# A change to a kernel

A Trainium2 kernel in Tile. Each change is traced through the code before it is run; then its result is given, and at the end why.

## The kernel

This version passes the check below. Parts that the changes do not touch are left out, as marked.

~~~python
import math
from contextlib import ExitStack
import concourse.bass as bass
import concourse.tile as tile
from concourse import mybir
from concourse.masks import make_identity
from concourse._compat import with_exitstack
F32 = mybir.dt.float32
BF16 = mybir.dt.bfloat16
I32 = mybir.dt.int32
AF = mybir.ActivationFunctionType
ALU = mybir.AluOpType
AX = mybir.AxisListType
PSUM = bass.MemoryType.PSUM
DRAM = bass.MemoryType.DRAM
P = 128
H = 4
D = 32
BAND = 16
EPS = 1e-5
NEG = -1e38
NT = 4
GA = 8
GB = 16
RUN = 32
SAFE = 30.0
LARGE = 1e20
EXP_SET = "natural_log_exp_and_others"
class Consts:
    pass
def load_constants(ctx, tc, x, t_wiT, t_woT, f_wiT, f_woT, w1T, w2T, cols, rows):
    nc = tc.nc
    B, T, FB, C = x.shape
    k = Consts()
    k.NI = w1T.shape[1] // P
    const = ctx.enter_context(tc.tile_pool(name="const", bufs=1))
    k.const = const
    k.cols = const.tile([P, 16], F32, name="cols_sb")
    nc.sync.dma_start(k.cols, cols)
    k.rows = const.tile([P, 3, C], F32, name="rows_sb")
    for i in range(3):
        nc.sync.dma_start(k.rows[:, i, :], rows[i : i + 1, :].partition_broadcast(P).squeeze(1))
    def weight(src, n, name):
        t = const.tile([P, n], F32, name=name)
        nc.scalar.dma_start(t, src)
        return t
    k.wiT = (weight(t_wiT, 3 * C, "t_wiT_sb"), weight(f_wiT, 3 * C, "f_wiT_sb"))
    k.woT = (weight(t_woT, C, "t_woT_sb"), weight(f_woT, C, "f_woT_sb"))
    k.w1T = weight(w1T, k.NI * P, "w1T_sb")
    k.w2T = const.tile([P, k.NI, C], F32, name="w2T_sb")
    nc.scalar.dma_start(k.w2T, w2T.rearrange("(j p) c -> p j c", p=P))
    k.ident = const.tile([P, P], F32, name="ident")
    make_identity(nc, k.ident)
    k.mhalf = const.tile([P, NT], F32, name="mhalf")
    nc.vector.memset(k.mhalf, -0.5)
    dram = ctx.enter_context(tc.tile_pool(name="dram", bufs=1, space=DRAM))
    k.x1 = [dram.tile([T, FB, C], F32, name=f"x1_{b}") for b in range(B)]
    return k
def shifted_path(tc, k, x, out):
    nc = tc.nc
    B, T, FB, C = x.shape
    NI = k.NI
    NC_T = T // P
    scale = 1.0 / math.sqrt(D)
    with ExitStack() as ctx:
        gconst = ctx.enter_context(tc.tile_pool(name="gconst", bufs=1))
        xpool = ctx.enter_context(tc.tile_pool(name="gx", bufs=3))
        work = ctx.enter_context(tc.tile_pool(name="gwork", bufs=3))
        small = ctx.enter_context(tc.tile_pool(name="gsmall", bufs=6))
        ps_s = ctx.enter_context(tc.tile_pool(name="gps_s", bufs=2, space=PSUM))
        ps = ctx.enter_context(tc.tile_pool(name="gps", bufs=4, space=PSUM))
        ident_b = gconst.tile([P, P], BF16, name="ident_b")
        nc.vector.tensor_copy(ident_b, k.ident)
        mask_t = gconst.tile([P, 3, P], BF16, name="mask_t")
        nc.gpsimd.memset(mask_t, 0.0)
# ... lines 76 to 80 left out
        mask_f = gconst.tile([P, NT, P], BF16, name="mask_f")
# ... lines 82 to 88 left out
        for i in (2, 7):
            t = gconst.tile([P, 1], F32, name=f"bqs{i}")
            nc.vector.tensor_scalar_mul(t, k.cols[:, i : i + 1], scale)
            bqs.append(t)
        def col(i):
            return k.cols[:, i : i + 1]
        def norm_transposed(src, w_col, b_col):
            stats = small.tile([P, NT, 6], F32, name="stats")
            mv = small.tile([P, NT, 2], F32, name="mv")
            for i in range(NT):
                nc.vector.bn_stats(stats[:, i, :], src(i))
                nc.vector.bn_aggr(mv[:, i, :], stats[:, i, :])
            rstd = small.tile([P, NT], F32, name="rstd")
            nc.gpsimd.tensor_scalar(rstd, mv[:, :, 1], EPS, None, ALU.add)
            nc.gpsimd.tensor_tensor(rstd, rstd, k.mhalf, ALU.pow)
            xh = work.tile([P, NT, C], F32, name="xh")
            xp = ps.tile([P, NT * P], F32, name="xp", tag="ps")
# ... lines 106 to 110 left out
            xnT = work.tile([P, NT * P], F32, name="xnT")
            nc.scalar.activation(xnT, xp, AF.Identity, bias=col(b_col), scale=col(w_col))
            return xnT
        def attention(src, dst, which, banks, mask, exp_after):
# ... lines 115 to 117 left out
            qp = ps.tile([P, NT * P], F32, name="qp", tag="ps")
            nc.tensor.matmul(qp, wi[:, 0:C], xnT, start=True, stop=True)
            qT = work.tile([P, NT * P], F32, name="qT")
            nc.scalar.activation(qT, qp, AF.Identity, bias=bqs[which], scale=scale)
            kp = ps.tile([P, NT * P], F32, name="kp", tag="ps")
            nc.tensor.matmul(kp, wi[:, C : 2 * C], xnT, start=True, stop=True)
            kT = work.tile([P, NT * P], F32, name="kT")
            nc.scalar.activation(kT, kp, AF.Identity, bias=col(c0 + 3), scale=1.0)
            vp = ps.tile([P, NT, C], F32, name="vp", tag="ps")
# ... lines 127 to 130 left out
            v = work.tile([P, NT, C], F32, name="v")
            nc.vector.tensor_copy(v, vp)
            pT = {}
            for bi, (rows_, _) in enumerate(banks):
                nb = sum(len(ks) for _, _, ks in rows_)
                nr = len(rows_)
                for hp in range(H // 2):
                    sp = ps_s.tile([P, 2, 512], F32, name="sp")
# ... lines 139 to 152 left out
                    nmax = small.tile([P, 2, nr], F32, name="nmax")
# ... lines 154 to 164 left out
                    p = work.tile([P, 2, nb * P], F32, name="p", tag="p")
                    rsum = small.tile([P, 2, nr], F32, name="rsum")
# ... lines 167 to 191 left out
                    for j in range(2):
                        tp = ps.tile([P, 512], F32, name="tp", tag="ps")
# ... lines 194 to 197 left out
                        t = work.tile([P, nb * P], F32, name="pT", tag="pT", bufs=6)
# ... lines 199 to 203 left out
            op = ps.tile([P, NT * P], F32, name="op", tag="ps")
# ... lines 205 to 214 left out
            oT = work.tile([P, NT * P], F32, name="oT")
            nc.scalar.activation(oT, op, AF.Identity, bias=col(c0 + 4), scale=1.0)
            yp = ps.tile([P, NT, C], F32, name="yp", tag="ps")
# ... lines 218 to 222 left out
        def order_act(ins, after):
            if after is not None:
                tc.add_manual_dep(
                    ins.ins, after.name,
                    mybir.DependencyInfo(mybir.DependencyClass.NoSync, mybir.DependencyReason.DATA),
                    reason="activation tables",
                )
# ... lines 230 to 234 left out
        for b in range(B):
            xv = x[b].rearrange("(o p) f c -> p o f c", p=P)
            x1v = k.x1[b].rearrange("(o p) f c -> p o f c", p=P)
            for f0 in range(0, FB, GA):
                xt = xpool.tile([P, GA, NC_T, C], F32, name="xt", tag="x")
                for o in range(NC_T):
                    nc.sync.dma_start(xt[:, :, o, :], xv[:, o, f0 : f0 + GA, :])
                for g in range(0, GA, seq_per):
                    cur = xt[:, g : g + seq_per].rearrange("p f o c -> p (f o) c")
                    rd = work.tile([P, NT, C], F32, name="rd")
# ... lines 245 to 254 left out
        for b in range(B):
            x1v = k.x1[b].rearrange("t f c -> f t c")
            outv = out[b].rearrange("t f c -> f t c")
            for t0 in range(0, T, GB):
                xt = xpool.tile([P, GB, C], F32, name="xb", tag="x")
                nc.sync.dma_start(xt, x1v[:, t0 : t0 + GB, :])
                x2 = xpool.tile([P, GB, C], F32, name="x2", tag="x2", bufs=2)
# ... lines 262 to 270 left out
                for g in range(0, GB, NT):
                    cur = x2[:, g : g + NT, :]
                    xnT = norm_transposed(lambda i: cur[:, i, :], 10, 11)
                    hT = work.tile([P, NI, NT * P], F32, name="hT", bufs=2)
                    for j in range(NI):
                        hp_ = ps.tile([P, NT * P], F32, name="hp", tag="ps")
# ... lines 277 to 280 left out
                    res = work.tile([P, NT, C], F32, name="res")
                    nc.gpsimd.tensor_tensor(
                        res, cur, k.rows[:, 2:3, :].to_broadcast([P, NT, C]), ALU.add
                    )
                    zp = ps.tile([P, NT, C], F32, name="zp", tag="ps")
                    for i in range(NT):
                        for j in range(NI):
                            nc.tensor.matmul(
                                zp[:, i], hT[:, j, i * P : (i + 1) * P], k.w2T[:, j, :],
                                start=(j == 0), stop=(j == NI - 1),
                            )
                    nc.vector.tensor_tensor(res, zp, res, ALU.add)
                    nc.sync.dma_start(outv[:, t0 + g : t0 + g + NT, :], res)
def fold(tc, k):
    nc = tc.nc
    const = k.const
    C = P
    scale = 1.0 / math.sqrt(D)
    def col(i):
        return k.cols[:, i : i + 1]
    k.ones = const.tile([P, P], F32, name="ones")
    nc.vector.memset(k.ones, 1.0)
    k.wf, k.wn, k.bq, k.orow = [], [], [], []
    tests = const.tile([P, 6], F32, name="tests")
    with tc.tile_pool(name="foldp", bufs=2) as fp, tc.tile_pool(name="foldps", bufs=1, space=PSUM) as pp:
        for a in range(2):
            c0 = 5 * a
            wi, wo = k.wiT[a], k.woT[a]
            bp = pp.tile([P, 2], F32, name="bp")
            nc.tensor.matmul(bp[:, 0:1], wi[:, 0:C], col(c0 + 1), start=True, stop=True)
            nc.tensor.matmul(bp[:, 1:2], wi[:, 2 * C : 3 * C], col(c0 + 1), start=True, stop=True)
            bq = const.tile([P, 1], F32, name=f"bq{a}")
            nc.vector.tensor_scalar(bq, bp[:, 0:1], col(c0 + 2), scale, ALU.add, ALU.mult)
            bv = fp.tile([P, 1], F32, name="bv")
            nc.vector.tensor_tensor(bv, bp[:, 1:2], col(c0 + 4), ALU.add)
            wf = const.tile([P, 3 * C], F32, name=f"wf{a}")
            nc.vector.tensor_scalar(wf[:, 0:C], wi[:, 0:C], col(c0), scale, ALU.mult, ALU.mult)
            nc.vector.tensor_scalar(wf[:, C : 3 * C], wi[:, C : 3 * C], col(c0), None, ALU.mult)
            wn = const.tile([P, C], F32, name=f"wn{a}")
            nc.vector.tensor_scalar(wn, wo, -1.0, None, ALU.mult)
            bvb = fp.tile([P, P], F32, name="bvb")
            nc.vector.tensor_scalar(bvb, k.ones, bv, None, ALU.mult)
            op = pp.tile([P, C], F32, name="op")
            nc.tensor.matmul(op, bvb, wo, start=True, stop=True)
            orow = const.tile([P, C], F32, name=f"orow{a}")
            nc.vector.tensor_tensor(orow, op, k.rows[:, a, :], ALU.add)
            brp = pp.tile([1, P], F32, name="brp")
            nc.tensor.matmul(brp, bq, k.ident, start=True, stop=True)
            br = fp.tile([1, P], F32, name="br")
            nc.vector.tensor_copy(br, brp)
            gq = pp.tile([P, P], F32, name="gq")
            nc.tensor.matmul(gq, wf[:, 0:C], wf[:, 0:C], start=True, stop=False)
            nc.tensor.matmul(gq, br, br, start=False, stop=True)
            gk = pp.tile([P, P], F32, name="gk")
            nc.tensor.matmul(gk, wf[:, C : 2 * C], wf[:, C : 2 * C], start=True, stop=True)
            gs = fp.tile([P, P], F32, name="gs")
            nc.vector.tensor_copy(gs, gq)
            nc.vector.tensor_tensor(gs, gk, gs, ALU.mult)
            for h in range(H):
                r = slice(h * D, (h + 1) * D)
                nc.vector.tensor_reduce(tests[r, 3 * a : 3 * a + 1], gs[r, r], AX.X, ALU.add)
            for j, w in ((1, wf[:, 2 * C : 3 * C]), (2, wo)):
                sq = fp.tile([P, P], F32, name="sq")
                nc.vector.tensor_tensor(sq, w, w, ALU.mult)
                nc.vector.tensor_reduce(tests[:, 3 * a + j : 3 * a + j + 1], sq, AX.X, ALU.add)
            k.wf.append(wf)
            k.wn.append(wn)
            k.bq.append(bq)
            k.orow.append(orow)
        b1p = pp.tile([P, k.NI], F32, name="b1p")
# ... lines 351 to 354 left out
        k.b1 = const.tile([P, k.NI], F32, name="b1")
        nc.vector.tensor_tensor(k.b1, b1p, k.cols[:, 12 : 12 + k.NI], ALU.add)
        k.w1f = const.tile([P, k.NI * P], F32, name="w1f")
        nc.vector.tensor_scalar(k.w1f, k.w1T, col(10), None, ALU.mult)
        tp = pp.tile([P, 6], F32, name="tp")
        nc.tensor.matmul(tp, k.ones, tests, start=True, stop=True)
        ok = fp.tile([P, 6], F32, name="ok")
        for a in range(2):
            nc.vector.tensor_scalar(
                ok[:, 3 * a : 3 * a + 1], tp[:, 3 * a : 3 * a + 1], SAFE * SAFE / (C * (C + 1)), None, ALU.is_le
            )
            nc.vector.tensor_scalar(
                ok[:, 3 * a + 1 : 3 * a + 3], tp[:, 3 * a + 1 : 3 * a + 3], LARGE, None, ALU.is_le
            )
        allok = fp.tile([P, 1], F32, name="allok")
        nc.vector.tensor_reduce(allok, ok, AX.X, ALU.min)
        flag = const.tile([P, 1], I32, name="flag")
        nc.vector.tensor_copy(flag, allok)
    return nc.values_load(flag[0:1, 0:1], min_val=0, max_val=1)
class Group:
    def __init__(self, path, src, dst, before=None, store=None):
        self.path, self.src, self.dst = path, src, dst
        self.before, self.store = before, store
    def load(self):
        if self.before is not None:
            self.before()
    def bias(self):
        pass
    def statistics(self):
        path, vector = self.path, self.path.vector
        self.mv = path.small.tile([P, NT, 2], F32, name="mv")
        stats = path.small.tile([P, NT, 6], F32, name="stats")
        for i in range(NT):
            vector.bn_stats(stats[:, i, :], self.src()[:, i, :])
        for i in range(NT):
            vector.bn_aggr(self.mv[:, i, :], stats[:, i, :])
    def root(self):
        path, gpsimd = self.path, self.path.gpsimd
        self.rstd = path.small.tile([P, NT], F32, name="rstd")
        gpsimd.tensor_scalar(self.rstd, self.mv[:, :, 1], EPS, None, ALU.add)
        gpsimd.tensor_tensor(self.rstd, self.rstd, path.k.mhalf, ALU.pow)
    def normalize(self):
        path, vector = self.path, self.path.vector
        self.xh = path.work.tile([P, NT, P], F32, name="xh", bufs=4)
        for i in range(NT):
            vector.tensor_scalar(
                self.xh[:, i, :], self.src()[:, i, :], self.mv[:, i, 0:1], self.rstd[:, i : i + 1],
                ALU.subtract, ALU.mult,
            )
    def transpose(self):
        path = self.path
        self.xp = path.bank([P, NT * P], "xp")
        for i in range(NT):
            path.tensor.transpose(self.xp[:, i * P : (i + 1) * P], self.xh[:, i, :], path.k.ident)
    def take_transposed(self):
        path = self.path
        self.xnT = path.work.tile([P, NT * P], F32, name="xnT")
        path.scalar.copy(self.xnT, self.xp)
    def first_half(self):
        pass
    def first_function(self):
        pass
    def first_mask(self):
        pass
    def second_half(self):
        pass
    def second_function(self):
        pass
    def second_mask(self):
        pass
    def last_sum(self):
        pass
    def queries_keys(self):
        pass
    def take_query(self):
        pass
    def take_key(self):
        pass
    def values(self):
        pass
    def take_values(self):
        pass
    def weigh(self):
        pass
    def invert(self):
        pass
    def divide(self):
        pass
    def output(self):
        pass
    def finish(self):
        pass
class Attention(Group):
    which = None
    def bias(self):
        self.dst_tile()
        self.path.gpsimd.tensor_tensor(
            self.dst(), self.src(), self.path.k.orow[self.which].unsqueeze(1).to_broadcast([P, NT, P]), ALU.add
        )
    def dst_tile(self):
        pass
    def queries_keys(self):
        path = self.path
        wf = path.k.wf[self.which]
        self.qp = path.bank([P, NT * P], "qp")
        path.tensor.matmul(self.qp, wf[:, 0:P], self.xnT, start=True, stop=True)
        self.kp = path.bank([P, NT * P], "kp")
        path.tensor.matmul(self.kp, wf[:, P : 2 * P], self.xnT, start=True, stop=True)
    def take_query(self):
        path = self.path
        self.qT = path.work.tile([P, NT * P], F32, name="qT")
        path.scalar.activation(self.qT, self.qp, AF.Identity, bias=path.k.bq[self.which], scale=1.0)
    def take_key(self):
        path = self.path
        self.kT = path.work.tile([P, NT * P], F32, name="kT")
        path.vector.tensor_copy(self.kT, self.kp)
    def values(self):
        path = self.path
        wv = path.k.wf[self.which][:, 2 * P : 3 * P]
        self.vp = path.bank([P, NT, P], "vp")
        for i in range(NT):
            path.tensor.matmul(self.vp[:, i], self.xnT[:, i * P : (i + 1) * P], wv, start=True, stop=True)
    def take_values(self):
        path = self.path
        self.v = path.work.tile([P, NT, P], F32, name="v")
        path.scalar.copy(self.v, self.vp)
    def invert(self):
        path = self.path
        ln = path.work.tile([P, NT * P], F32, name="ln", bufs=2)
        path.scalar.activation(ln, self.rp, AF.Ln)
        self.r0 = path.work.tile([P, NT * P], F32, name="r0", bufs=2)
        path.scalar.activation(self.r0, ln, AF.Exp, scale=-1.0)
    def divide(self):
        path, vector = self.path, self.path.vector
        t = path.work.tile([P, NT * P], F32, name="t", bufs=2)
        vector.tensor_tensor(t, self.rp, self.r0, ALU.mult)
        u = path.work.tile([P, NT * P], F32, name="u", bufs=2)
        vector.tensor_tensor(u, self.op, self.r0, ALU.mult)
        self.oT = path.work.tile([P, NT * P], F32, name="oT", bufs=2)
        vector.scalar_tensor_tensor(self.oT, t, 2.0, u, ALU.subtract, ALU.mult)
    def output(self):
        path = self.path
        self.yp = path.bank([P, NT, P], "yp")
        for i in range(NT):
            path.tensor.matmul(
                self.yp[:, i], self.oT[:, i * P : (i + 1) * P], path.k.wn[self.which], start=True, stop=True
            )
    def finish(self):
        self.path.vector.tensor_tensor(self.dst(), self.yp, self.dst(), ALU.add)
        if self.store is not None:
            self.store(self.dst())
def rows_of(h):
    return slice(h * D, (h + 1) * D)
class OverTime(Attention):
    which = 0
    W = 3 * P
    def dst_tile(self):
        rd = self.path.work.tile([P, NT, P], F32, name="rd", bufs=5)
        self.dst = lambda: rd
    def scores(self, s):
        path = self.path
        W, a = self.W, 2 * s * P
        self.sp = [path.bank([P, W], "sp") for h in range(H)]
        for h in range(H):
            r = rows_of(h)
            path.tensor.matmul(
                self.sp[h][:, 0 : 2 * P], self.kT[r, a : a + P], self.qT[r, a : a + 2 * P], start=True, stop=True
            )
        for h in range(H):
            r = rows_of(h)
            path.tensor.matmul(
                self.sp[h][:, 2 * P : W], self.kT[r, a + P : a + 2 * P], self.qT[r, a + P : a + 2 * P],
                start=True, stop=True,
            )
    def weights(self, s):
        path = self.path
        for h in range(H):
            path.scalar.activation(self.p[:, s, h, 0 : self.W], self.sp[h], AF.Exp)
    def mask(self, s):
        path = self.path
        for n in (2, 0):
            blk = self.block(s, n)
            path.gpsimd.affine_select(
                out=blk, in_=blk, compare_op=ALU.is_ge, fill=path.zero, base=0,
                pattern=[[0, H], [1, P]], channel_multiplier=-1,
            )
    def block(self, s, n):
        return self.p[:, s, :, n * P : (n + 1) * P]
    def add(self, engine, s):
        engine.tensor_tensor(self.block(s, 3), self.block(s, 1), self.block(s, 2), ALU.add)
    def first_half(self):
        self.p = self.path.work.tile([P, 2, H, self.W + P], F32, name="pt", tag="p", bufs=2)
        self.scores(0)
    def first_function(self):
        self.weights(0)
    def first_mask(self):
        self.mask(0)
        self.add(self.path.gpsimd, 0)
    def second_half(self):
        self.scores(1)
    def second_function(self):
        self.weights(1)
    def second_mask(self):
        self.mask(1)
    def last_sum(self):
        self.add(self.path.vector, 1)
    def weigh(self):
        path = self.path
        p, v, W = self.p, self.v, self.W
        rp = path.bank([P, 2, 2 * P], "rp")
        sums = p.rearrange("p s h (n q) -> p s h n q", q=P)[:, :, :, 0:4:3, :]
        for h in range(H):
            path.tensor.matmul(rp[rows_of(h), :, :], path.k.ones[:, 0:D], sums[:, :, h], start=True, stop=True)
        op = path.bank([P, 2, 2 * P], "op")
        for s in range(2):
            for h in range(H):
                r = rows_of(h)
                path.tensor.matmul(op[r, s, :], v[:, 2 * s, r], p[:, s, h, 0 : 2 * P], start=True, stop=False)
            for h in range(H):
                r = rows_of(h)
                path.tensor.matmul(
                    op[r, s, P : 2 * P], v[:, 2 * s + 1, r], p[:, s, h, 2 * P : W], start=False, stop=True
                )
        self.op = op.rearrange("p s q -> p (s q)")
        self.rp = rp.rearrange("p s q -> p (s q)")
class OverBands(Attention):
    which = 1
    by_vector = 1
    def scores(self, heads):
        path = self.path
        self.sp = {h: path.bank([P, NT * P], "sp") for h in heads}
        for i in range(NT):
            c = slice(i * P, (i + 1) * P)
            for h in heads:
                r = rows_of(h)
                path.tensor.matmul(self.sp[h][:, c], self.kT[r, c], self.qT[r, c], start=True, stop=True)
    def first_function(self):
        for h in range(H):
            self.path.scalar.activation(self.p[:, h].rearrange("p i q -> p (i q)"), self.sp[h], AF.Exp)
    def first_mask(self):
        path = self.path
        for h in range(H - self.by_vector):
            blk = self.p[:, h]
            for s in (1, -1):
                path.gpsimd.affine_select(
                    out=blk, in_=blk, compare_op=ALU.is_ge, fill=path.zero, base=BAND,
                    pattern=[[0, NT], [-s, P]], channel_multiplier=s,
                )
    def second_mask(self):
        path = self.path
        for h in range(H - self.by_vector, H):
            blk = self.p[:, h]
            path.vector.tensor_tensor(blk, blk, path.band.unsqueeze(1).to_broadcast([P, NT, P]), ALU.mult)
    def take_key(self):
        path = self.path
        self.kT = path.work.tile([P, NT * P], F32, name="kT")
        path.scalar.copy(self.kT, self.kp)
    def first_half(self):
        self.p = self.path.work.tile([P, H, NT, P], F32, name="pf", tag="p", bufs=2)
        self.scores(range(H))
    def weigh(self):
        path = self.path
        self.rp = path.bank([P, NT * P], "rp")
        for h in range(H):
            path.tensor.matmul(
                self.rp[rows_of(h), :], path.k.ones[:, 0:D], self.p[:, h].rearrange("p i q -> p (i q)"),
                start=True, stop=True,
            )
        self.op = path.bank([P, NT * P], "op")
        for i in range(NT):
            c = slice(i * P, (i + 1) * P)
            for h in range(H):
                r = rows_of(h)
                path.tensor.matmul(self.op[r, c], self.v[:, i, r], self.p[:, h, i, :], start=True, stop=True)
class FeedForward(Group):
    def bias(self):
        path = self.path
        self.res = path.work.tile([P, NT, P], F32, name="res")
        path.gpsimd.tensor_tensor(
            self.res, self.src(), path.k.rows[:, 2:3, :].to_broadcast([P, NT, P]), ALU.add
        )
    def hidden(self, js):
        path = self.path
        for j in js:
            self.hp[j] = path.bank([P, NT * P], "hp")
            path.tensor.matmul(self.hp[j], path.k.w1f[:, j * P : (j + 1) * P], self.xnT, start=True, stop=True)
    def gelus(self, js):
        path = self.path
        for j in js:
            path.scalar.activation(self.hT[:, j, :], self.hp[j], AF.Gelu, bias=path.k.b1[:, j : j + 1], scale=1.0)
    def first_half(self):
        self.hp = {}
        self.hT = self.path.work.tile([P, self.path.k.NI, NT * P], F32, name="hT")
        self.hidden((0, 1))
    def first_function(self):
        self.gelus((0, 1))
    def second_half(self):
        self.hidden((2, 3))
    def second_function(self):
        self.gelus((2, 3))
    def weigh(self):
        path, NI = self.path, self.path.k.NI
        self.zp = path.bank([P, NT, P], "zp")
        for i in range(NT):
            for j in range(NI):
                path.tensor.matmul(
                    self.zp[:, i], self.hT[:, j, i * P : (i + 1) * P], path.k.w2T[:, j, :],
                    start=(j == 0), stop=(j == NI - 1),
                )
    def divide(self):
        self.path.vector.tensor_tensor(self.res, self.zp, self.res, ALU.add)
        self.store(self.res)
class InOrder:
    def __init__(self, tc, engine):
        self.tc, self.engine = tc, engine
    def __getattr__(self, name):
        emit = getattr(self.engine, name)
        def pinned(*args, **kwargs):
            return self.tc.keep_in_program_order(emit(*args, **kwargs))
        return pinned
class BoundedPath:
    def __init__(self, ctx, tc, k):
        self.tc, self.nc, self.k = tc, tc.nc, k
        self.xpool = ctx.enter_context(tc.tile_pool(name="xpool", bufs=3))
        self.work = ctx.enter_context(tc.tile_pool(name="work", bufs=3))
        self.small = ctx.enter_context(tc.tile_pool(name="small", bufs=6))
        self.ps = ctx.enter_context(tc.tile_pool(name="ps", bufs=8, space=PSUM))
        self.tensor, self.vector = InOrder(tc, tc.nc.tensor), InOrder(tc, tc.nc.vector)
        self.scalar, self.gpsimd = InOrder(tc, tc.nc.scalar), InOrder(tc, tc.nc.gpsimd)
        self.zero = 0.0
        once = ctx.enter_context(tc.tile_pool(name="once", bufs=1))
        self.band = once.tile([P, P], F32, name="band")
        tc.nc.gpsimd.memset(self.band, 1.0)
        for s in (1, -1):
            tc.nc.gpsimd.affine_select(
                out=self.band, in_=self.band, compare_op=ALU.is_ge, fill=0.0, base=BAND,
                pattern=[[-s, P]], channel_multiplier=s,
            )
    def bank(self, shape, name):
        return self.ps.tile(shape, F32, name=name, tag="ps")
    def groups(self, x, out):
        nc, k = self.nc, self.k
        B, T, FB, C = x.shape
        NC_T = T // P
        S = NT // NC_T
        for b in range(B):
            xv = x[b].rearrange("(o p) f c -> p o f c", p=P)
            x1v = k.x1[b].rearrange("(o p) f c -> p o f c", p=P)
            for f0 in range(0, FB, GA):
                held = {}
                def load(f0=f0, xv=xv, held=held):
                    held["x"] = self.xpool.tile([P, GA, NC_T, C], F32, name="xt", tag="x")
                    for o in range(NC_T):
                        nc.sync.dma_start(held["x"][:, :, o, :], xv[:, o, f0 : f0 + GA, :])
                for g in range(0, GA, S):
                    def src(g=g, held=held):
                        return held["x"][:, g : g + S].rearrange("p f o c -> p (f o) c")
                    def store(t, f=f0 + g, x1v=x1v):
                        for o in range(NC_T):
                            nc.sync.dma_start(
                                x1v[:, o, f : f + S, :],
                                t.rearrange("p (f o) c -> p f o c", o=NC_T)[:, :, o, :],
                            )
                    yield OverTime(self, src, None, load if g == 0 else None, store)
        for b in range(B):
            x1v = k.x1[b].rearrange("t f c -> f t c")
            outv = out[b].rearrange("t f c -> f t c")
            for r0 in range(0, T, RUN):
                run = []
                for t0 in range(r0, r0 + RUN, GB):
                    held = {}
                    def load(t0=t0, x1v=x1v, held=held):
                        held["x"] = self.xpool.tile([P, GB, C], F32, name="xb", tag="x")
                        nc.sync.dma_start(held["x"], x1v[:, t0 : t0 + GB, :])
                        held["x2"] = self.xpool.tile([P, GB, C], F32, name="x2", tag="x2", bufs=2 * RUN // GB)
                    def part(name, g, held=held):
                        return lambda: held[name][:, g : g + NT, :]
                    def store(t, g, outv=outv):
                        nc.sync.dma_start(outv[:, g : g + NT, :], t)
                    run += [(t0 + g, part("x", g), part("x2", g), None if g else load, store) for g in range(0, GB, NT)]
                for i, (_, x_, x2, load, _) in enumerate(run):
                    g = OverBands(self, x_, x2, load)
                    if i == len(run) - 1:
                        g.by_vector = 2
                    yield g
                for g, _, x2, _, store in run:
                    yield FeedForward(self, x2, None, None, lambda t, g=g, store=store: store(t, g))
    def run(self, x, out):
        groups = list(self.groups(x, out))
        def do(n, *names):
            if 0 <= n < len(groups):
                for name in names:
                    getattr(groups[n], name)()
        def at(n, kind):
            return 0 <= n < len(groups) and isinstance(groups[n], kind)
        self.scalar.preload_act_table_set(EXP_SET)
        for n in range(-10, len(groups) + 2):
            feeds = [at(n - 2 + i, FeedForward) for i in range(5)]
            bands = [at(n - 2 + i, OverBands) for i in range(5)]
            do(n + 10, "load")
            do(n + 3, "statistics")
            if bands[2] and feeds[1]:
                self.scalar.preload_act_table_set(EXP_SET)
            do(n, "first_half", "first_function", "first_mask")
            do(n + 2, "normalize")
            do(n + 3, "root")
            if bands[2]:
                do(n, "second_mask")
            if feeds[2] and feeds[3]:
                do(n + 1, "transpose", "take_transposed")
            do(n - 1, "weigh")
            if not feeds[1]:
                do(n - 1, "invert")
            if bands[2]:
                do(n - 2, "output", "finish")
            do(n - 1, "divide")
            if feeds[3] and not feeds[2]:
                do(n + 1, "transpose", "take_transposed")
            do(n, "second_half", "second_function")
            if not bands[2]:
                do(n, "second_mask", "bias")
                if at(n + RUN // NT, OverBands):
                    do(n + RUN // NT, "bias")
                do(n - 2, "output", "finish")
            do(n + 1, "queries_keys", "take_query", "take_key", "values", "take_values")
            do(n, "last_sum")
            if at(n + 2, Attention):
                do(n + 2, "transpose", "take_transposed")
def bounded_path(tc, k, x, out):
    with ExitStack() as ctx:
        BoundedPath(ctx, tc, k).run(x, out)
@with_exitstack
def conv_seq_kernel(
    ctx: ExitStack,
    tc: tile.TileContext,
    x: bass.AP,
# ... lines 791 to 796 left out
    cols: bass.AP,
    rows: bass.AP,
    out: bass.AP,
):
    k = load_constants(ctx, tc, x, t_wiT, t_woT, f_wiT, f_woT, w1T, w2T, cols, rows)
    bounded = fold(tc, k)
    with tc.If(bounded > 0) as cmp:
# ... lines 804 to 806 left out
def kernel(**inputs):
    import numpy as np
    import concourse.bacc as bacc
    from concourse.bass_utils import run_bass_kernel_spmd
    a = {k.removeprefix("L0_conv_"): np.asarray(v) for k, v in inputs.items()}
    C = a["x"].shape[-1]
    columns = []
    for k in ("t", "f"):
        columns += [a[f"ln_{k}_w"], a[f"ln_{k}_b"], *a[f"{k}_bi"].reshape(3, C)]
    columns += [a["ln_n_w"], a["ln_n_b"], *a["b1"].reshape(-1, C)]
    arrays = {
        "x": a["x"],
# ... lines 819 to 824 left out
        "cols": np.stack(columns, axis=1),
        "rows": np.stack([a["t_bo"], a["f_bo"], a["b2"]]),
    }
    arrays = {f"in_{k}": np.ascontiguousarray(v) for k, v in arrays.items()}
    nc = bacc.Bacc("TRN2", target_bir_lowering=False, num_devices=1)
    args = [
        nc.dram_tensor(k, v.shape, mybir.dt.from_np(v.dtype), kind="ExternalInput").ap()
        for k, v in arrays.items()
    ]
    args.append(nc.dram_tensor("out", a["x"].shape, F32, kind="ExternalOutput").ap())
    with tile.TileContext(nc, schedule_with_timeline_sim=True) as tc:
        conv_seq_kernel(tc, *args)
    r = run_bass_kernel_spmd(nc, [arrays], core_ids=[0])
    return r.results[0]["out"]
~~~

## The check

Each version is built for the chip and then run in the instruction-level simulator with its race detector on. The run must end, and the outputs must be finite and agree with the reference within bounds. A version can fail by a data race, a semaphore race, a deadlock, NaN or inf, wrong values, a read of memory that it has not written, or a refusal by the build. The simulator fills memory that was never written with NaN and refuses most reads of bytes that still belong to an earlier tile. Tile gives a tile its slot at its first write; tiles of one tag take their slots in the order in which the code first writes them, while other ready work may be reordered; a deadlock over slots is found when the kernel is built.

## Change 1, to the kernel above

~~~diff
--- before.py
+++ after.py
@@ -1,5 +1,6 @@
 import math
 from contextlib import ExitStack
+from functools import partial
 import concourse.bass as bass
 import concourse.tile as tile
 from concourse import mybir
@@ -371,6 +372,10 @@
         flag = const.tile([P, 1], I32, name="flag")
         nc.vector.tensor_copy(flag, allok)
     return nc.values_load(flag[0:1, 0:1], min_val=0, max_val=1)
+def by_rows(t):
+    return t.rearrange("p (t i q) -> p i t q", i=NT, q=D)
+def by_tile(t):
+    return t.rearrange("p (i t q) -> p i t q", i=NT, q=D)
 class Group:
     def __init__(self, path, src, dst, before=None, store=None):
         self.path, self.src, self.dst = path, src, dst
@@ -395,21 +400,25 @@
         gpsimd.tensor_tensor(self.rstd, self.rstd, path.k.mhalf, ALU.pow)
     def normalize(self):
         path, vector = self.path, self.path.vector
-        self.xh = path.work.tile([P, NT, P], F32, name="xh", bufs=4)
+        self.xh = path.work.tile([P, NT, P], F32, name="xh", bufs=2)
         for i in range(NT):
             vector.tensor_scalar(
                 self.xh[:, i, :], self.src()[:, i, :], self.mv[:, i, 0:1], self.rstd[:, i : i + 1],
                 ALU.subtract, ALU.mult,
             )
-    def transpose(self):
-        path = self.path
-        self.xp = path.bank([P, NT * P], "xp")
+    def turn(self):
+        path = self.path
+        z = path.work.tile([P, H, P], F32, name="z", bufs=2)
+        path.vector.transpose(
+            z.rearrange("p c (t q) -> p c t q", q=D), self.xh.rearrange("p t (c q) -> p c t q", q=D)
+        )
+        self.turned = path.dram.tile([H, D, NT, P], F32, name="turned")
         for i in range(NT):
-            path.tensor.transpose(self.xp[:, i * P : (i + 1) * P], self.xh[:, i, :], path.k.ident)
-    def take_transposed(self):
+            path.nc.sync.dma_start(self.turned[:, :, i, :].rearrange("c a x -> a c x"), z[rows_of(i)])
+    def fetch(self):
         path = self.path
         self.xnT = path.work.tile([P, NT * P], F32, name="xnT")
-        path.scalar.copy(self.xnT, self.xp)
+        path.nc.sync.dma_start(self.xnT, self.turned.rearrange("c a i x -> (c a) (i x)"))
     def first_half(self):
         pass
     def first_function(self):
@@ -447,12 +456,9 @@
 class Attention(Group):
     which = None
     def bias(self):
-        self.dst_tile()
         self.path.gpsimd.tensor_tensor(
             self.dst(), self.src(), self.path.k.orow[self.which].unsqueeze(1).to_broadcast([P, NT, P]), ALU.add
         )
-    def dst_tile(self):
-        pass
     def queries_keys(self):
         path = self.path
         wf = path.k.wf[self.which]
@@ -467,7 +473,7 @@
     def take_key(self):
         path = self.path
         self.kT = path.work.tile([P, NT * P], F32, name="kT")
-        path.vector.tensor_copy(self.kT, self.kp)
+        path.scalar.copy(self.kT, self.kp)
     def values(self):
         path = self.path
         wv = path.k.wf[self.which][:, 2 * P : 3 * P]
@@ -487,9 +493,9 @@
     def divide(self):
         path, vector = self.path, self.path.vector
         t = path.work.tile([P, NT * P], F32, name="t", bufs=2)
-        vector.tensor_tensor(t, self.rp, self.r0, ALU.mult)
+        vector.tensor_tensor(by_rows(t), by_tile(self.rp), by_tile(self.r0), ALU.mult)
         u = path.work.tile([P, NT * P], F32, name="u", bufs=2)
-        vector.tensor_tensor(u, self.op, self.r0, ALU.mult)
+        vector.tensor_tensor(by_rows(u), by_tile(self.op), by_tile(self.r0), ALU.mult)
         self.oT = path.work.tile([P, NT * P], F32, name="oT", bufs=2)
         vector.scalar_tensor_tensor(self.oT, t, 2.0, u, ALU.subtract, ALU.mult)
     def output(self):
@@ -502,15 +508,12 @@
     def finish(self):
         self.path.vector.tensor_tensor(self.dst(), self.yp, self.dst(), ALU.add)
         if self.store is not None:
-            self.store(self.dst())
+            self.store()
 def rows_of(h):
     return slice(h * D, (h + 1) * D)
 class OverTime(Attention):
     which = 0
     W = 3 * P
-    def dst_tile(self):
-        rd = self.path.work.tile([P, NT, P], F32, name="rd", bufs=5)
-        self.dst = lambda: rd
     def scores(self, s):
         path = self.path
         W, a = self.W, 2 * s * P
@@ -605,10 +608,6 @@
         for h in range(H - self.by_vector, H):
             blk = self.p[:, h]
             path.vector.tensor_tensor(blk, blk, path.band.unsqueeze(1).to_broadcast([P, NT, P]), ALU.mult)
-    def take_key(self):
-        path = self.path
-        self.kT = path.work.tile([P, NT * P], F32, name="kT")
-        path.scalar.copy(self.kT, self.kp)
     def first_half(self):
         self.p = self.path.work.tile([P, H, NT, P], F32, name="pf", tag="p", bufs=2)
         self.scores(range(H))
@@ -629,9 +628,8 @@
 class FeedForward(Group):
     def bias(self):
         path = self.path
-        self.res = path.work.tile([P, NT, P], F32, name="res")
         path.gpsimd.tensor_tensor(
-            self.res, self.src(), path.k.rows[:, 2:3, :].to_broadcast([P, NT, P]), ALU.add
+            self.dst(), self.src(), path.k.rows[:, 2:3, :].to_broadcast([P, NT, P]), ALU.add
         )
     def hidden(self, js):
         path = self.path
@@ -641,7 +639,10 @@
     def gelus(self, js):
         path = self.path
         for j in js:
-            path.scalar.activation(self.hT[:, j, :], self.hp[j], AF.Gelu, bias=path.k.b1[:, j : j + 1], scale=1.0)
+            path.scalar.activation(
+                by_rows(self.hT[:, j, :]), by_tile(self.hp[j]), AF.Gelu,
+                bias=path.k.b1[:, j : j + 1], scale=1.0,
+            )
     def first_half(self):
         self.hp = {}
         self.hT = self.path.work.tile([P, self.path.k.NI, NT * P], F32, name="hT")
@@ -662,8 +663,8 @@
                     start=(j == 0), stop=(j == NI - 1),
                 )
     def divide(self):
-        self.path.vector.tensor_tensor(self.res, self.zp, self.res, ALU.add)
-        self.store(self.res)
+        self.path.vector.tensor_tensor(self.dst(), self.zp, self.dst(), ALU.add)
+        self.store()
 class InOrder:
     def __init__(self, tc, engine):
         self.tc, self.engine = tc, engine
@@ -681,6 +682,7 @@
         self.ps = ctx.enter_context(tc.tile_pool(name="ps", bufs=8, space=PSUM))
         self.tensor, self.vector = InOrder(tc, tc.nc.tensor), InOrder(tc, tc.nc.vector)
         self.scalar, self.gpsimd = InOrder(tc, tc.nc.scalar), InOrder(tc, tc.nc.gpsimd)
+        self.dram = ctx.enter_context(tc.tile_pool(name="turns", bufs=3, space=DRAM))
         self.zero = 0.0
         once = ctx.enter_context(tc.tile_pool(name="once", bufs=1))
         self.band = once.tile([P, P], F32, name="band")
@@ -692,53 +694,69 @@
             )
     def bank(self, shape, name):
         return self.ps.tile(shape, F32, name=name, tag="ps")
+    @staticmethod
+    def of_times(ap, i, f):
+        o = ap.shape[0] // P
+        return ap.rearrange("(o t q) f c -> o q t f c", o=o, q=D)[i % o][:, :, f]
+    @staticmethod
+    def of_bands(ap, a, n):
+        return ap[a : a + n].rearrange("t (m q) c -> q (t m) c", q=D)
+    def quad(self, held, name, bufs):
+        held[name] = self.xpool.tile([P, NT, NT, P], F32, name=name, tag=name, bufs=bufs)
     def groups(self, x, out):
         nc, k = self.nc, self.k
         B, T, FB, C = x.shape
         NC_T = T // P
-        S = NT // NC_T
         for b in range(B):
-            xv = x[b].rearrange("(o p) f c -> p o f c", p=P)
-            x1v = k.x1[b].rearrange("(o p) f c -> p o f c", p=P)
             for f0 in range(0, FB, GA):
                 held = {}
-                def load(f0=f0, xv=xv, held=held):
-                    held["x"] = self.xpool.tile([P, GA, NC_T, C], F32, name="xt", tag="x")
-                    for o in range(NC_T):
-                        nc.sync.dma_start(held["x"][:, :, o, :], xv[:, o, f0 : f0 + GA, :])
-                for g in range(0, GA, S):
-                    def src(g=g, held=held):
-                        return held["x"][:, g : g + S].rearrange("p f o c -> p (f o) c")
-                    def store(t, f=f0 + g, x1v=x1v):
-                        for o in range(NC_T):
-                            nc.sync.dma_start(
-                                x1v[:, o, f : f + S, :],
-                                t.rearrange("p (f o) c -> p f o c", o=NC_T)[:, :, o, :],
-                            )
-                    yield OverTime(self, src, None, load if g == 0 else None, store)
+                def load(i, f0=f0, b=b, held=held):
+                    if i == 0:
+                        self.quad(held, "x", 4)
+                    f = f0 + i // NC_T * NT
+                    nc.sync.dma_start(held["x"][rows_of(i)], self.of_times(x[b], i, slice(f, f + NT)))
+                def store(g, f0=f0, b=b, held=held):
+                    for i in range(NT if g % 2 else 0):
+                        f = f0 + i // NC_T * NT + g
+                        nc.sync.dma_start(
+                            self.of_times(k.x1[b], i, slice(f - 1, f + 1)), held["res"][rows_of(i), :, g - 1 : g + 1]
+                        )
+                def part(name, g, held=held):
+                    if name == "res" and name not in held:
+                        self.quad(held, "res", 2)
+                    return held[name][:, :, g]
+                for g in range(NT):
+                    yield OverTime(self, partial(part, "x", g), partial(part, "res", g), partial(load, g), partial(store, g))
         for b in range(B):
-            x1v = k.x1[b].rearrange("t f c -> f t c")
-            outv = out[b].rearrange("t f c -> f t c")
             for r0 in range(0, T, RUN):
                 run = []
                 for t0 in range(r0, r0 + RUN, GB):
                     held = {}
-                    def load(t0=t0, x1v=x1v, held=held):
-                        held["x"] = self.xpool.tile([P, GB, C], F32, name="xb", tag="x")
-                        nc.sync.dma_start(held["x"], x1v[:, t0 : t0 + GB, :])
-                        held["x2"] = self.xpool.tile([P, GB, C], F32, name="x2", tag="x2", bufs=2 * RUN // GB)
+                    def load(i, t0=t0, b=b, held=held):
+                        if i == 0:
+                            self.quad(held, "x", 4)
+                            self.quad(held, "x2", 2 * RUN // GB)
+                        nc.sync.dma_start(
+                            held["x"][rows_of(i)].rearrange("q g t c -> q (g t) c"), self.of_bands(k.x1[b], t0 + NT * i, NT)
+                        )
+                    def store(g, t0=t0, b=b, held=held):
+                        for i in range(NT if g % 2 else 0):
+                            nc.sync.dma_start(
+                                self.of_bands(out[b], t0 + NT * i + g - 1, 2),
+                                held["res"][rows_of(i), g - 1 : g + 1].rearrange("q g t c -> q (g t) c"),
+                            )
                     def part(name, g, held=held):
-                        return lambda: held[name][:, g : g + NT, :]
-                    def store(t, g, outv=outv):
-                        nc.sync.dma_start(outv[:, g : g + NT, :], t)
-                    run += [(t0 + g, part("x", g), part("x2", g), None if g else load, store) for g in range(0, GB, NT)]
-                for i, (_, x_, x2, load, _) in enumerate(run):
-                    g = OverBands(self, x_, x2, load)
+                        if name == "res" and name not in held:
+                            self.quad(held, "res", 2)
+                        return held[name][:, g]
+                    run += [(g, part, load, store) for g in range(NT)]
+                for i, (g, part, load, _) in enumerate(run):
+                    group = OverBands(self, partial(part, "x", g), partial(part, "x2", g), partial(load, g))
                     if i == len(run) - 1:
-                        g.by_vector = 2
-                    yield g
-                for g, _, x2, _, store in run:
-                    yield FeedForward(self, x2, None, None, lambda t, g=g, store=store: store(t, g))
+                        group.by_vector = 2
+                    yield group
+                for g, part, _, store in run:
+                    yield FeedForward(self, partial(part, "x2", g), partial(part, "res", g), None, partial(store, g))
     def run(self, x, out):
         groups = list(self.groups(x, out))
         def do(n, *names):
@@ -752,34 +770,31 @@
             feeds = [at(n - 2 + i, FeedForward) for i in range(5)]
             bands = [at(n - 2 + i, OverBands) for i in range(5)]
             do(n + 10, "load")
-            do(n + 3, "statistics")
+            do(n + 4, "statistics")
             if bands[2] and feeds[1]:
                 self.scalar.preload_act_table_set(EXP_SET)
             do(n, "first_half", "first_function", "first_mask")
-            do(n + 2, "normalize")
-            do(n + 3, "root")
+            do(n + 2, "fetch")
+            do(n + 3, "normalize", "turn")
+            do(n + 4, "root")
             if bands[2]:
                 do(n, "second_mask")
-            if feeds[2] and feeds[3]:
-                do(n + 1, "transpose", "take_transposed")
             do(n - 1, "weigh")
             if not feeds[1]:
                 do(n - 1, "invert")
             if bands[2]:
                 do(n - 2, "output", "finish")
             do(n - 1, "divide")
-            if feeds[3] and not feeds[2]:
-                do(n + 1, "transpose", "take_transposed")
             do(n, "second_half", "second_function")
             if not bands[2]:
                 do(n, "second_mask", "bias")
                 if at(n + RUN // NT, OverBands):
                     do(n + RUN // NT, "bias")
+            do(n + 1, "queries_keys", "take_query", "take_key")
+            if not bands[2]:
                 do(n - 2, "output", "finish")
-            do(n + 1, "queries_keys", "take_query", "take_key", "values", "take_values")
+            do(n + 1, "values", "take_values")
             do(n, "last_sum")
-            if at(n + 2, Attention):
-                do(n + 2, "transpose", "take_transposed")
 def bounded_path(tc, k, x, out):
     with ExitStack() as ctx:
         BoundedPath(ctx, tc, k).run(x, out)
~~~

### Trace

1. The diff, in order.
   - Imports: `partial`. New views `by_rows`, `by_tile`.
   - `normalize`: tag `xh` goes from 4 to 2 slots.
   - `transpose`/`take_transposed` (a PSUM bank) become `turn` (vector transpose into `z`, four DMAs to DRAM tile `turned`) and `fetch` (DMA into `xnT`).
   - `bias`, `finish`, `divide`: `rd` and the work tile `res` go; both write through `self.dst()`. `take_key` is on scalar for all attention.
   - `divide` and `gelus` write columns in (t i q) order.
   - New DRAM pool `turns`, `bufs=3`.
   - `groups`: quads [128,4,4,128] in tags `x` (4 slots), `x2` (4), `res` (2). `load(i)` fills only partitions 32i..32i+31; each group carries `partial(load, g)`. Stores run at odd g.
   - `run`: statistics and root at n+4, normalize and turn at n+3, fetch at n+2; finish moved after `take_key`.

2. Sizes. `p` is [P,2,H,512], so 16384 B per slot; `W = 3 * P` with blocks `2 * s * P` gives T = 256 and NC_T = 2; hidden (0..3) gives NI = 4. Does the pool growth fit?
   - xpool: 10 slots of 8192 = 81920.
   - work: xh 4096, z 4096, xnT/qT/kT/v 24576, ln/r0/t/u/oT 20480, p 32768, hT 24576; sum 110592.
   - small, padded to 32 B: 960. once: 512.
   - const, with fold's printed tiles: 18176.
   - Total 212160 B. The Trainium skill's SBUF page gives about 208 KiB usable on trn2, 212992 B. It fits by several hundred bytes on the printed tiles; part of fold is left out, so the margin is only for those.

3. Is the new transpose right? `z[32i+a, c, 32t+q] = xh[32i+q, t, 32c+a]`, as the skill's vector page describes independent 32×32 blocks. `turned[c,a,i,32t+q]` receives it, and `fetch` reads row 32c+a, column 128i+32t+q. The feature is 32c+a. Partition 32i+q, slot t came from `of_times(..., i)`, whose token is 32t+q of tile i. The columns are tile i in token order. Both operands of the transpose are fp32 in SBUF, with shape [128,4,4,32]. Consistent.

4. Does the way back agree? `by_rows` puts (i,t,q) at column 128t+32i+q. `self.oT[:, i * P : (i + 1) * P]` then gives output partition 32i+q in slot t, the quad's layout. The gelu path does the same for `hT`. `tensor_tensor` with `self.rp` or `self.op` has one PSUM input and `r0` in SBUF, which is legal.

5. Stage order: group m is turned in iteration m-3 and fetched in m-2. Each `turned` tile is written by four DMAs and then read, with dependencies that Tile tracks. `rstd` for m is made in m-4 and used in m-3. No missing producer.

6. `res` slots: time quad q is first written by bias in iteration 4q, and last read by the store of group 4q+3, in 4q+5. Quad q+2 starts in 4q+8. Feed-forward ends in 4q+4. Odd g stores g-1 and g, both finished. Two slots suffice.

7. Does the per-group load come soon enough for time groups? Quad 0 loads parts 0,1,2,3 in n = -10,-9,-8,-7. The first whole-partition read is `statistics` of group 0, in n = -4. A middle quad has the same distance: parts at 4q-10..4q-7, read at 4q-4. Bias comes at 4q. The slot is reused by quad q+4 at 4q+6, after the last bias at 4q+3. That place holds.

8. Do band groups have an earlier reader? Yes: `if at(n + RUN // NT, OverBands): do(n + RUN // NT, "bias")`, with RUN // NT = 8. Let G be the first band group, with g = 0.
   - n = G-10: `load(0)` makes `x` and `x2`, fills partitions 0..31.
   - n = G-9: `load(1)`, 32..63.
   - n = G-8: `load(2)`, 64..95. Later in the same iteration `groups[n]` is an OverTime, so `not bands[2]` holds, and `at(G, OverBands)` holds: bias of G runs.
   - n = G-7: `load(3)`, 96..127.

9. What does that bias read? `self.src()` is `held["x"][:, 0]`, all 128 partitions, [P,4,128]. The gpsimd `tensor_tensor` writes all of `x2[:, 0]` from it. Partitions 96..127 of this quad have no writer yet in program order; their only writer is the DMA traced one iteration later. Could scheduling rescue it? Tile builds dependencies from the traced order, so the later DMA becomes a write after this read, never its producer. Could another quad's load have written them? Each quad is a fresh tile from `self.quad`, so what lies there is an earlier tile's bytes, or nothing.

10. Is it only that group? G+1 takes bias in G-7, after `load(3)` in that iteration, so it is covered. The second quad of the run repeats the fault: group G+4 has bias at G-4, while its `load(3)` is at G-3. A later run meets it too, since n = G'-8 is then a FeedForward. The old `load` filled the whole tile at G-10, so its bias at G-8 was covered.

11. Do x1 reads race with the time stores? Loads go through the DRAM tiles `k.x1[b]` in traced order, and part loads come no earlier than the old whole load. In `of_bands`, (t m) merges, since t's stride of 128 rows is four times m's 32. Bands use `x2` from iteration m-8, while feed `statistics` for F+7 is at F+3, after the band's finish at F+1. No further fault.

12. Weighing: layouts, slots and space hold on the printed lines. The bias read of partitions 96..127 at iteration G-8 precedes their load on every schedule and is met before any output can be compared. The forecast is a refused read of unwritten or foreign bytes.

Verdict before the run: it reads memory that it has not written, or goes out of bounds (chance of passing: 4 in 100).

### Result

The version read memory that it had not written, or went out of bounds.

~~~text
RuntimeError: Attempt to read data for sbuf tensor x_14880 (id: 1894) accessed memory that's potentially conflicting with
  - x_12904 (line 705, id: 1646)
~~~

## Trying a fix

Steps 8 to 10 found the fault: the tile read, `x_14880`, is a band quad, and `x_12904`, made at line 705, is the earlier `x` tile whose bytes still lie under the unloaded partitions. All four parts must precede the early `bias`.

~~~diff
--- before.py
+++ after.py
@@ -767,8 +767,8 @@
             return 0 <= n < len(groups) and isinstance(groups[n], kind)
         self.scalar.preload_act_table_set(EXP_SET)
-        for n in range(-10, len(groups) + 2):
+        for n in range(-11, len(groups) + 2):
             feeds = [at(n - 2 + i, FeedForward) for i in range(5)]
             bands = [at(n - 2 + i, OverBands) for i in range(5)]
-            do(n + 10, "load")
+            do(n + 11, "load")
             do(n + 4, "statistics")
             if bands[2] and feeds[1]:
~~~

`load(3)` of band group G's quad moves to G-8, ahead of `bias` there; the second quad follows alike. Starting at -11 keeps group 0's first part. Reuse of an `x` slot moves to 4q-11, still after the old time quad's last bias at 4q-13, so four slots suffice and no space is added. Band loads one iteration sooner remain behind the needed `x1` stores if several batches separate them. Unrun band and feed-forward stages are the main risk. Chance of passing: 77 in 100.

The patched version passed the check.

The run bears out the cause: with the load lead and the loop start moved together, all four parts come before the early `bias`, and the check passed. The patch cures the fault. It keeps the part loads and gives up one iteration of slot slack, since each `x` slot is taken again at 4q-11 instead of 4q-10. The shape of `x` is not printed, so the try's condition that several batches keep the band loads behind the `x1` stores rests on the run that passed. It was not run on a chip.

## Why change 1 failed

The rule that decides the case is the stated check's: most reads, this `tensor_tensor`'s among them, may not meet memory that was never written or bytes that still belong to an earlier tile. Before the change, `load` filled the whole tile at G-10, which protected the same bias lines.

By the code, a chip would be harmed: the bias would put stale values of another tile into `x2`, and the later DMA cannot mend that (not run).

The trace in hindsight. Steps 8 and 9 decided it, and step 10 extends it to the second quad. In the patched version the last part is issued at G-8 for the first quad and at G-4 for the second, in each case ahead of the bias in the same iteration.

The result settles step 9's open choice, "an earlier tile's bytes, or nothing": an earlier `x` tile. Step 2's total covered only the printed tiles of `fold`; as the program was built and run, space was not the obstacle. The failing run does not itself test the layouts of steps 3 and 4; the patched version keeps those lines and passed.

To carry over. When one whole-tile load is split into parts spread over pipeline iterations, look at each reader of the tile, including any stage called far ahead such as `do(n + RUN // NT, "bias")`, and check that every part it reads is issued before it.
